# A change to a kernel

A Trainium2 kernel in raw Bass. Each change is traced through the code before it is run; then its result is given, and at the end why.

## The inputs

From the reference program:

~~~python
kernel_name = 'mk_metaformer_d1_conv_nchw512_r2_c18b30'
~~~

The reference program's inputs, by name, type and shape:

~~~text
x: float32 [8, 256, 32, 32]
L0_conv_qkv_w: float32 [768, 256, 1, 1]
L0_conv_agg_dw_w: float32 [768, 1, 5, 5]
L0_conv_agg_pw_w: float32 [768, 8, 1, 1]
L0_conv_proj_w: float32 [256, 512, 1, 1]
L0_conv_bn_gamma: float32 [256]
L0_conv_bn_beta: float32 [256]
L0_conv_bn_mean: float32 [256]
L0_conv_bn_var: float32 [256]
L0_ffn_router_w: float32 [11, 256]
L0_ffn_W1: float32 [6, 256, 341]
L0_ffn_b1: float32 [6, 341]
L0_ffn_W2: float32 [6, 341, 256]
L0_ffn_b2: float32 [6, 256]
~~~

## The kernel

This version passes the check below. Parts that the changes do not touch are left out, as marked.

~~~python
import numpy as np
from contextlib import ExitStack
import concourse.bass as bass
from concourse import mybir
F32 = mybir.dt.float32
F16 = mybir.dt.float16
U32 = mybir.dt.uint32
ALU = mybir.AluOpType
ACT = mybir.ActivationFunctionType
AX_X = mybir.AxisListType.X
P = 128
B, C, HH, WW = 8, 256, 32, 32
T = HH * WW
CT = C // P
QKV = 3 * C
QT = QKV // P
DIM = 8
TAPS = 5
E, F = 6, 341
FT = (E * F + P - 1) // P
NP_ = 11
CH = 512
NCH = T // CH
TT = T // P
HG = P // DIM
RD = P + HG
WB = 2
GB = 4
LAG = 3
X_SCALE, W_SCALE, G_SCALE = 256.0, 64.0, 16.0
LN_C_EPS, LN_T_EPS, ATT_EPS, BN_EPS = 1e-6, 1e-5, 1e-15, 1e-5
CENTER = (TAPS // 2) * TAPS + TAPS // 2
LAST_TAP = CENTER + 1
BASE_TAPS = [CENTER + TAPS, CENTER - TAPS, CENTER - 1, CENTER + 2 * TAPS, CENTER - 2 * TAPS, CENTER - 2,
             CENTER + TAPS + 1, CENTER - TAPS - 1]
def base_taps(first, m):
    return (0 if m < 2 else len(BASE_TAPS)) if first else 3
def tap_order(first, pair):
    skip = BASE_TAPS[:base_taps(first, 2 * pair)] + [CENTER, LAST_TAP]
    return [CENTER] + [t for t in range(TAPS * TAPS) if t not in skip] + [LAST_TAP, None]
def tap_ops(first, pair):
    return sum(2 * len(tap_order(first, p)) for p in range(pair))
def schedule(a, d, c, f):
    o = []
    features = iter(range(NCH * FT if f else 0))
    def second(n):
        o.append(("second", n))
        if n % FT == FT - 1:
            o.append(("final", n // FT))
    def ffn(k):
        for _ in range(k):
            n = next(features, None)
            if n is not None:
                o.append(("ffn", n))
                if n > 0:
                    o.append(("gsplit", n - 1))
                if n >= LAG:
                    second(n - LAG)
    def with_base(items):
        for item in items:
            o.append(item)
            o.extend(waiting[:at_a_time])
            del waiting[:at_a_time]
    def qkv(m):
        with_base(("qkv", m, ch) for ch in range(NCH))
    def agg(*ms):
        o.extend(("agg", m, ch) for m in ms for ch in range(NCH))
    first = d and not c
    waiting = [("base", 1, m, i) for m in range(2, QT) for i in range(base_taps(first, m))] if d else []
    at_a_time = 6 if first else 1
    def spread_out(items, every):
        for n, item in enumerate(items):
            o.append(item)
            if n % every == every - 1:
                ffn(1)
    if d:
        qkv(4)
        qkv(5)
    if a:
        o.extend([("squares", 0), ("sums", 0)])
    if a and not d:
        o.append(("weights", 0))
    if c:
        agg(4, 5)
        ffn(1)
        with_base([("kv", 1, 0), ("kv", 1, 1)])
        o.append(("mask", 1))
    if a:
        o.append(("stats", 0, 0))
    ffn(1)
    if a:
        o.extend([("stats", 0, 1), ("rnorm", 0)])
    if c:
        spread_out([("att", 1, t) for t in range(TT)], 2)
        o.append(("scale", 1))
    ffn(2)
    if a:
        o.extend([("rbc", 0, ch) for ch in range(NCH)] + [("apply", 0)])
    if a and not d:
        o.append(("weights", 1))
    if c:
        o.extend(("back", 1, ch, g) for ch in range(NCH) for g in range(2))
    ffn(1)
    if a:
        o.extend([("high", 0), ("low", 0)])
    if c:
        with_base(("proj", ch, m) for ch in range(NCH) for m in range(CT))
    ffn(1)
    if d:
        o.append(("relu_q",))
        spread_out([("tok", t) for t in range(2)], 2)
    if c:
        o.extend([("squares", 1), ("sums", 1)])
    if d:
        spread_out([("tok", t) for t in range(2, TT)], 2)
        with_base([("kv", 0, 0), ("kv", 0, 1)])
        o.append(("mask", 0))
    if c:
        o.extend([("stats", 1, 0), ("rnorm", 1)])
    ffn(1)
    if d:
        spread_out([("att", 0, t) for t in range(TT)], 2)
        o.append(("scale", 0))
    if c:
        o.extend([("rbc", 1, ch) for ch in range(NCH)] + [("apply", 1)])
    ffn(2)
    if d:
        o.extend(("back", 0, ch, g) for ch in range(NCH) for g in range(2))
    if c:
        o.extend([("high", 1), ("usum",), ("low", 1)])
    if a:
        qkv(0)
        qkv(1)
    if c:
        o.append(("logits",))
    ffn(1)
    o.extend(waiting)
    if d:
        agg(0, 1)
    waiting = [("base", 0, m, i) for m in range(2) for i in range(base_taps(not d, m))] if a else []
    ffn(2)
    if a:
        qkv(2)
    if d:
        with_base(("agg", m, ch) for m in (2, 3) for ch in range(NCH))
    o.extend(waiting)
    ffn(2)
    if c:
        o.append(("exp",))
    ffn(NCH * FT)
    if f:
        o.append(("gsplit", NCH * FT - 1))
        second(NCH * FT - LAG)
    for ch in range(NCH):
        if a:
            o.append(("qkv", 3, ch))
        if f:
            second(NCH * FT - LAG + 1 + ch)
    return o
BANKED = ("qkv", "agg", "kv", "stats", "rbc", "att", "back", "proj", "tok", "logits", "ffn")
def fills(order):
    return {it: n for n, it in enumerate([it for it in order if it[0] in BANKED])}
def past(s, k):
    return not isinstance(s, int) or s >= k
def build(nc, x, w_qkv, w_dw, w_pw, w_proj, bn, bn_rows, w_router, w1, b1, w2, b2, parts, out):
    with ExitStack() as ctx:
        def sb(name, shape, dt=F32):
            return ctx.enter_context(nc.sbuf_tensor(name, shape, dt))
        def sem(name):
            return ctx.enter_context(nc.semaphore(name))
        wqh, wql = (sb(n, [P, CT, QKV], F16) for n in ("wqh", "wql"))
        w1h, w1l = (sb(n, [P, CT, FT * P], F16) for n in ("w1h", "w1l"))
        w2h, w2l = (sb(n, [P, FT, C], F16) for n in ("w2h", "w2l"))
        wp = sb("wp", [P, 2 * CT, C])
        pw = sb("pw", [P, QT, P])
        dww = sb("dww", [P, QT, TAPS * TAPS])
        b1s = sb("b1s", [P, FT])
        b2s = sb("b2s", [P, CT, E])
        rws = sb("rws", [P, CT, NP_])
        pws = sb("pws", [P, FT + E, NP_])
        bnc = sb("bnc", [P, 4, CT])
        ident = sb("ident", [P, P])
        blk = sb("blk", [P, P])
        hm = sb("hm", [P, HG])
        mean_w = sb("mean_w", [P, P])
        spread = sb("spread", [P, P])
        iota11 = sb("iota11", [P, NP_])
        pbias = sb("pbias", [P, CT])
        xa = sb("xa", [P, CT, T])
        nrm = sb("nrm", [P, CT, T])
        xh, xl = (sb(n, [P, CT, T], F16) for n in ("xh", "xl"))
        yrs = [sb(f"yr{i}", [P, CT, T]) for i in range(2)]
        ths, tls = ([sb(f"{n}{i}", [P, CT, T], F16) for i in range(2)] for n in ("th", "tl"))
        rb = sb("rb", [P, T])
        qkvs = sb("qkvs", [P, QT, T])
        dwo = sb("dwo", [P, QT, T])
        qr = sb("qr", [P, 2, T])
        kt = sb("kt", [P, TT, 2, P])
        vt = sb("vt", [P, TT, 2, P + 2])
        ac = sb("ac", [P, 2, T])
        kvr = sb("kvr", [P, 2, P + 1])
        kvm = sb("kvm", [P, 2, RD])
        tapb = sb("tapb", [P, 2, T])
        den = sb("den", [P, TT, 2, HG])
        sum_b = sb("sum_b", [P, 2, CH])
        hb = sb("hb", [P, GB, CH])
        gh, gl = (sb(n, [P, GB, CH], F16) for n in ("gh", "gl"))
        st = [sb(f"st{i}", [P, 2, TT]) for i in range(2)]
        sv = [sb(f"sv{i}", [P, 4, TT]) for i in range(2)]
        mhalf = sb("mhalf", [P, TT])
        us = sb("us", [P, CT])
        lg = sb("lg", [P, 16])
        mx = sb("mx", [P, 8])
        ix = sb("ix", [P, 8], U32)
        rt = sb("rt", [P, 16])
        ex = sb("ex", [P, 16])
        wsel = sb("wsel", [P, 2, NP_])
        ewt = sb("ewt", [P, FT + E, NP_])
        ewr = sb("ewr", [P, FT + E])
        ews = [sb(f"ew{i}", [P, FT + E]) for i in range(2)]
        obt = sb("obt", [P, CT, E])
        ewg = [sb(f"ewg{i}", [P, FT + E]) for i in range(2)]
        obs = [sb(f"ob{i}", [P, CT]) for i in range(2)]
        w1r = dwo[:, 0:4, :].rearrange("p (k a) n -> p k (a n)", k=CT)
        wqr = dwo[:, 4:6, :].rearrange("p a n -> p (a n)")[:, 0:CT * QKV].rearrange("p (k n) -> p k n", k=CT)
        w2r = [yr[:].rearrange("p a (t n) -> p (a t) n", n=C) for yr in yrs]
        bnr = qr[:, :, 0:C]
        dacc = ctx.enter_context(nc.psum_tensor("dacc", [P, 2, T], F32))
        acc = ctx.enter_context(nc.psum_tensor("acc", [P, CT, CH], F32))
        wbk = [ctx.enter_context(nc.psum_tensor(f"wbk{i}", [P, CH], F32)) for i in range(WB)]
        wq_loaded = sem("wq_loaded")
        w1_loaded = sem("w1_loaded")
        bn_loaded = sem("bn_loaded")
        w_loaded = sem("w_loaded")
        x_loaded = sem("x_loaded")
        yr_loaded = sem("yr_loaded")
        w2_loaded = sem("w2_loaded")
        out_stored = sem("out_stored")
        mean_made = sem("mean_made")
        consts_made = sem("consts_made")
        setup_pool = sem("setup_pool")
        q_means = sem("q_means")
        w1_means = sem("w1_means")
        q_centred = sem("q_centred")
        w1_centred = sem("w1_centred")
        q_high = sem("q_high")
        w_high = sem("w_high")
        q_split = sem("q_split")
        weights_ready = sem("weights_ready")
        bn_root = sem("bn_root")
        setup_dve = sem("setup_dve")
        bank_filled = sem("bank_filled")
        bank_drained = sem("bank_drained")
        squared = [sem(f"squared{i}") for i in range(2)]
        summed = [sem(f"summed{i}") for i in range(2)]
        ln_chain = [sem(f"ln_chain{i}") for i in range(2)]
        diag_made = [sem(f"diag_made{i}") for i in range(2)]
        normed = [sem(f"normed{i}") for i in range(2)]
        high_made = [sem(f"high_made{i}") for i in range(2)]
        low_made = [sem(f"low_made{i}") for i in range(2)]
        taps = sem("taps")
        tap_scaled = sem("tap_scaled")
        tap_added = sem("tap_added")
        kvm_made = [sem(f"kvm_made{i}") for i in range(2)]
        rden_made = [sem(f"rden_made{i}") for i in range(2)]
        att_scaled = [sem(f"att_scaled{i}") for i in range(2)]
        q_relued = sem("q_relued")
        y_made = sem("y_made")
        u_made = sem("u_made")
        max_made = sem("max_made")
        exp_made = sem("exp_made")
        route = sem("route")
        g_high = sem("g_high")
        g_scaled = sem("g_scaled")
        g_low = sem("g_low")
        summed_up = sem("summed_up")
        acc_drained = sem("acc_drained")
        out_made = sem("out_made")
        ew_chain = sem("ew_chain")
        pool_gate = sem("pool_gate")
        dve_gate = sem("dve_gate")
        SEED = 4
        NB = CT * NCH
        ROUTE = 13
        block = ctx.enter_context(nc.Block())
        KINDS = [(1, 0, 0, 0), (1, 1, 0, 0), (1, 1, 1, 0), (1, 1, 1, 1), (0, 1, 1, 1), (0, 0, 1, 1), (0, 0, 0, 1)]
        FULL = KINDS[3]
        ORD = {k: schedule(*k) for k in KINDS}
        FIL = {k: fills(o) for k, o in ORD.items()}
        NF = {k: len(f) for k, f in FIL.items()}
        assert all(n % WB == 0 for n in NF.values()) and B % 2 == 0
        def tail(it):
            return min(NF[k] - (FIL[k][it] + 1) for k in KINDS[:4])
        def is_first(j):
            return isinstance(j, int) and j == 0
        def taps_done(j, pair):
            if is_first(j):
                return tap_ops(True, pair)
            return j * tap_ops(False, QT // 2) + (tap_ops(True, QT // 2) - tap_ops(False, QT // 2)
                                                  + tap_ops(False, pair))
        def base_done(j, m):
            def before(first, m):
                return sum(base_taps(first, i) for i in range(m))
            if is_first(j):
                return before(True, m)
            return j * before(False, QT) + (before(True, QT) - before(False, QT) + before(False, m))
        def drained_qkv(kind, base, d, m):
            if d == 1 and m < 4:
                return base - tail(("qkv", m, NCH - 1))
            return base + (FIL[kind]["qkv", m, NCH - 1] + 1)
        def clip(tap):
            dy, dx = tap // TAPS - TAPS // 2, tap % TAPS - TAPS // 2
            oy, iy, ny = max(0, -dy), max(0, dy), HH - abs(dy)
            ox, ix, nx = max(0, -dx), max(0, dx), WW - abs(dx)
            return (slice(oy, oy + ny), slice(ox, ox + nx)), (slice(iy, iy + ny), slice(ix, ix + nx))
        def run_steps(eng, step):
            base = 0
            for s in range(3):
                step(KINDS[s], s, s % 2, base)
                base += NF[KINDS[s]]
            pairs = (B - 4) // 2
            with eng.Fori(0, pairs) as it:
                step(FULL, it * 2 + 3, 1, it * (2 * NF[FULL]) + base)
                step(FULL, it * 2 + 4, 0, it * (2 * NF[FULL]) + (base + NF[FULL]))
            base += 2 * pairs * NF[FULL]
            for s in range(3 + 2 * pairs, B + 3):
                kind = KINDS[max(3, 4 + s - B)]
                step(kind, s, s % 2, base)
                base += NF[kind]
        @block.sync
        def _(sp):
            sp.dma_start(wqr, w_qkv.rearrange("(k p) n -> p k n", p=P)).then_inc(wq_loaded, 16)
            sp.dma_start(xa[:], x[0].rearrange("(k p) n -> p k n", p=P)).then_inc(x_loaded, 16)
            sp.dma_start(w1r, w1.rearrange("(k p) n -> p k n", p=P)).then_inc(w1_loaded, 16)
            sp.dma_start(rws[:], w_router.rearrange("(k p) n -> p k n", p=P)).then_inc(w1_loaded, 16)
            sp.dma_start(bnc[:], bn).then_inc(bn_loaded, 16)
            for i in range(2):
                sp.dma_start(bnr[:, i, :], bn_rows[i:i + 1, :].to_broadcast([P, C])).then_inc(bn_loaded, 16)
            sp.dma_start(wp[:], w_proj.rearrange("(k p) n -> p k n", p=P)).then_inc(bn_loaded, 16)
            for i in range(2):
                sp.dma_start(w2r[i], w2.rearrange("(i t p) n -> i p t n", p=P, i=2)[i]).then_inc(w2_loaded, 16)
            sp.dma_start(dww[:], w_dw.rearrange("(k p) n -> p k n", p=P)).then_inc(w_loaded, 16)
            for g in range(HG):
                sp.dma_start(pw[g * DIM:(g + 1) * DIM, :, :], w_pw.rearrange("i (m n) -> i m n", m=QT)
                             ).then_inc(w_loaded, 16)
            sp.dma_start(b2s[:], b2.rearrange("(k p) n -> p k n", p=P)).then_inc(w_loaded, 16)
            sp.dma_start(b1s[:], b1).then_inc(w_loaded, 16)
            sp.dma_start(pws[:], parts.rearrange("p (t n) -> p t n", n=NP_)).then_inc(w_loaded, 16)
            sp.wait_ge(weights_ready, 1)
            for i in range(2):
                sp.dma_start(yrs[i][:], x[i].rearrange("(k p) n -> p k n", p=P)).then_inc(yr_loaded, 16)
            def step(kind, s, par, base):
                if kind[0] and (not isinstance(s, int) or s < B - 1):
                    sp.wait_ge(normed[0], s * 2 + 2)
                    sp.dma_start(xa[:], x[bass.ds(s + 1, 1)].rearrange("o (k p) n -> p (o k) n", p=P)
                                 ).then_inc(x_loaded, 16)
                if kind[3]:
                    jf = s - 3
                    yr = yrs[1 - par]
                    for c in range(NCH):
                        sp.wait_ge(out_made, jf * NB + (SEED + (c + 1) * CT))
                        sp.dma_start(out[bass.ds(jf, 1), :, c * CH:(c + 1) * CH].rearrange("o (k p) n -> p (o k) n", p=P),
                                     yr[:, :, c * CH:(c + 1) * CH]).then_inc(out_stored, 16)
                    if not isinstance(s, int) or s <= B:
                        sp.wait_ge(out_stored, jf * (16 * NCH) + 16 * NCH)
                        sp.dma_start(yr[:], x[bass.ds(s - 1, 1)].rearrange("o (k p) n -> p (o k) n", p=P)
                                     ).then_inc(yr_loaded, 16)
# ... lines 368 to 370 left out
        def _(pe):
# ... lines 372 to 388 left out
            def step(kind, s, par, base):
# ... lines 390 to 394 left out
                for it in ORD[kind]:
# ... lines 396 to 479 left out
                    elif what == "logits":
                        pe.wait_ge(u_made, j * 2 + 2)
                        for k in range(CT):
                            last = nc.tensor.matmul(b[:, 0:NP_], us[:, k:k + 1].to_broadcast([P, P]), rws[:, k, :],
                                                    start=(k == 0), stop=(k == CT - 1))
                    elif what == "ffn":
                        f = it[1]
                        c, t = f // FT, f % FT
# ... lines 488 to 491 left out
            def split_product(dst, wh, wl, dh, dl, m, c):
                parts = [(w, d, k) for w, d in ((wh, dh), (wh, dl), (wl, dh)) for k in range(CT)]
                for i, (w, d, k) in enumerate(parts):
                    last = nc.tensor.matmul(dst, w[:, k, m * P:(m + 1) * P], d[:, k, c * CH:(c + 1) * CH],
                                            start=(i == 0), stop=(i == len(parts) - 1))
                return last
            def second(kind, jf, base, f):
                c, t = f // FT, f % FT
                pe.wait_ge(g_low, jf * (NCH * FT) + (f + 1))
                if t == 0:
                    pe.wait_ge(acc_drained, jf * NB + (SEED + c * CT))
                for m in range(CT):
                    for i, (w, d) in enumerate(((w2h, gh), (w2h, gl), (w2l, gh))):
                        last = nc.tensor.matmul(acc[:, m, :], w[:, t, m * P:(m + 1) * P], d[:, f % GB, :],
                                                start=(t == 0 and i == 0), stop=(t == FT - 1 and i == 2),
                                                skip_group_check=True)
                if t == FT - 1:
                    last.then_inc(summed_up, 1)
            run_steps(pe, step)
        @block.scalar
        def _(act):
            act.wait_ge(consts_made, 1)
            act.sem_inc(acc_drained, SEED)
            def step(kind, s, par, base):
# ... lines 516 to 521 left out
                for it in ORD[kind]:
# ... lines 523 to 555 left out
                    if what == "high":
                        L = it[1]
# ... lines 558 to 562 left out
                    if what == "gsplit":
                        f = it[1]
                        if f == 0:
                            act.wait_ge(route, jf * ROUTE + ROUTE)
                        act.wait_ge(bank_drained, base + (FIL[kind]["ffn", f] + 1))
                        w = ewg[1 - par][:, f % FT:f % FT + 1]
                        nc.scalar.activation(gh[:, f % GB, :], hb[:, f % GB, :], ACT.Copy, scale=w).then_inc(g_high, 1)
                        continue
                    if what == "squares":
                        L = it[1]
# ... lines 573 to 585 left out
                    if what == "usum":
# ... lines 587 to 592 left out
                        continue
                    if what == "exp":
                        act.wait_ge(max_made, j + 1)
                        nc.scalar.activation(ex[:, 0:NP_], lg[:, 0:NP_], ACT.Exp, bias=rt[:, 0:1],
# ... lines 597 to 667 left out
                    elif what == "logits":
                        last = nc.scalar.activation(lg[:, 0:NP_], b[:, 0:NP_], ACT.Copy)
                    elif what == "ffn":
                        f = it[1]
                        last = nc.scalar.activation(hb[:, f % GB, :], b[:], ACT.Gelu, bias=b1s[:, f % FT:f % FT + 1],
# ... lines 673 to 676 left out
        def _(pool):
            chain = [0]
            def after(ins):
                chain[0] += 1
                ins.then_inc(setup_pool, 1)
                pool.wait_ge(setup_pool, chain[0])
# ... lines 683 to 697 left out
                                 allow_small_or_imprecise_dtypes=True))
            nc.gpsimd.memset(ex[:], 0.0).then_inc(consts_made, 1)
            pool.sem_inc(out_made, SEED)
            def norm_sums(L, s, jj, src):
                if L == 0:
                    pool.wait_ge(x_loaded, jj * 16 + 16)
                else:
                    pool.wait_ge(y_made, jj * NB + NB)
                if past(s, 3):
                    pool.wait_ge(u_made, s * 2 - 4)
                nc.gpsimd.tensor_tensor(rb[:, :], src[:, 0, :], src[:, 1, :], ALU.add).then_inc(summed[L], 1)
                pool.wait_ge(squared[L], jj * 2 + 2)
                nc.gpsimd.tensor_tensor(nrm[:, 0, :], nrm[:, 0, :], nrm[:, 1, :], ALU.add).then_inc(summed[L], 1)
            def norm_scale(L, jj, eps, kind, base):
                pool.wait_ge(bank_drained, base + (FIL[kind]["stats", L, 1 - L] + 1))
                m, q = st[L][:, 0, :], st[L][:, 1, :]
                nc.gpsimd.tensor_tensor(sv[L][:, 0, :], m, m, ALU.mult).then_inc(ln_chain[L], 1)
                pool.wait_ge(ln_chain[L], jj * 4 + 1)
                nc.gpsimd.tensor_tensor(sv[L][:, 1, :], q, sv[L][:, 0, :], ALU.subtract).then_inc(ln_chain[L], 1)
                pool.wait_ge(ln_chain[L], jj * 4 + 2)
                pool.sem_inc(pool_gate, 1)
                nc.gpsimd.tensor_scalar(sv[L][:, 2, :], sv[L][:, 1, :], 1.0, eps, ALU.mult, ALU.add
                                        ).then_inc(ln_chain[L], 1)
                pool.wait_ge(ln_chain[L], jj * 4 + 3)
                nc.gpsimd.tensor_tensor(sv[L][:, 3, :], sv[L][:, 2, :], mhalf[:], ALU.pow).then_inc(ln_chain[L], 1)
                pool.wait_ge(ln_chain[L], jj * 4 + 4)
                nc.gpsimd.tensor_tensor(rb[:].rearrange("p (t n) -> p t n", n=P),
                                        ident[:].unsqueeze(1).to_broadcast([P, TT, P]),
                                        sv[L][:, 3, :].unsqueeze(2).to_broadcast([P, TT, P]),
                                        ALU.mult).then_inc(diag_made[L], 1)
            def norm_apply(L, src, kind, base):
                pool.wait_ge(bank_drained, base + (FIL[kind]["rbc", L, NCH - 1] + 1))
                for m in range(CT):
                    nc.gpsimd.tensor_tensor(nrm[:, m, :], src[:, m, :], rb[:, :], ALU.mult).then_inc(normed[L], 1)
            def mask_kv(h, kind, base):
                pool.wait_ge(bank_drained, base + (FIL[kind]["kv", h, 1] + 1))
                pool.sem_inc(pool_gate, 1)
                for g in range(2):
                    nc.gpsimd.tensor_tensor(kvm[:, g, 0:P], kvr[:, g, 0:P], blk[:], ALU.mult).then_inc(kvm_made[h], 1)
                    nc.gpsimd.tensor_scalar(kvm[:, g, P:RD], hm[:], kvr[:, g, P:P + 1], 0.0, ALU.mult, ALU.add
                                            ).then_inc(kvm_made[h], 1)
            def scale_att(h, jj):
                for c in range(NCH):
                    pool.wait_ge(rden_made[h], jj * 2 + (c + 1))
                    tl = slice(c * (CH // P), (c + 1) * (CH // P))
                    v = kt[:, tl].rearrange("p t g (h i) -> p (t g h) i", i=DIM)
                    r = den[:, tl].rearrange("p t g h -> p (t g h)").unsqueeze(2).to_broadcast([P, CH // P * 2 * HG, DIM])
                    nc.gpsimd.tensor_tensor(v, v, r, ALU.mult).then_inc(att_scaled[h], 1)
            def lows(L, jj, high, low):
                for m in range(CT):
                    pool.wait_ge(high_made[L], jj * 2 + (m + 1))
                    nc.gpsimd.tensor_tensor(low[:, m, :], nrm[:, m, :], high[:, m, :], ALU.subtract
                                            ).then_inc(low_made[L], 1)
            def step(kind, s, par, base):
                j = s - 2
                jf = s - 3
                for it in ORD[kind]:
                    what = it[0]
                    if what == "sums":
                        norm_sums(it[1], s, (s, j)[it[1]], (xa, yrs[par])[it[1]])
                    elif what == "base":
                        d, m, i = it[1:]
                        done = base_done(s - d, m)
                        pool.wait_ge(tap_scaled, done + (i + 1))
                        d3 = dwo[:, m, :].rearrange("p (y x) -> p y x", x=WW)
                        if i == 0:
                            pool.sem_inc(pool_gate, 1)
                            ins = nc.gpsimd.memset(d3[:, HH - 1:HH, :], 0.0)
                        else:
                            pool.wait_ge(tap_added, done + i)
                            (oy, ox), (iy, ix) = clip(BASE_TAPS[i])
                            t3 = tapb[:, i % 2, :].rearrange("p (y x) -> p y x", x=WW)
                            ins = nc.gpsimd.tensor_tensor(d3[:, oy, ox], d3[:, oy, ox], t3[:, iy, ix], ALU.add)
                        ins.then_inc(tap_added, 1)
                    elif what == "low":
                        L = it[1]
                        lows(L, (s, j)[L], (xh, ths[par])[L], (xl, tls[par])[L])
                    elif what == "rnorm":
                        norm_scale(it[1], (s, j)[it[1]], (LN_C_EPS, LN_T_EPS)[it[1]], kind, base)
                    elif what == "apply":
                        L = it[1]
                        norm_apply(L, (xa, yrs[par])[L], kind, base)
                    elif what == "mask":
                        mask_kv(it[1], kind, base)
                    elif what == "scale":
                        scale_att(it[1], s - 1 - it[1])
                    elif what == "proj":
                        c, m = it[1:]
                        if c == 0 and m == 0:
                            pool.wait_ge(yr_loaded, j * 16 + 16)
                        pool.wait_ge(bank_drained, base + (FIL[kind][it] + 1))
                        v = yrs[par][:, m, c * CH:(c + 1) * CH]
                        nc.gpsimd.tensor_tensor(v, v, sum_b[:, m, :], ALU.add).then_inc(y_made, 1)
                    elif what == "final":
                        c = it[1]
                        for m in range(CT):
                            pool.wait_ge(acc_drained, jf * NB + (SEED + c * CT + m + 1))
                            v = yrs[1 - par][:, m, c * CH:(c + 1) * CH]
                            nc.gpsimd.tensor_tensor(v, v, sum_b[:, m, :], ALU.add).then_inc(out_made, 1)
                    elif what == "gsplit":
                        f = it[1]
                        pool.wait_ge(g_high, jf * (NCH * FT) + (f + 1))
                        pool.sem_inc(pool_gate, 1)
                        nc.gpsimd.tensor_scalar(hb[:, f % GB, :], hb[:, f % GB, :], ewg[1 - par][:, f % FT:f % FT + 1],
                                                0.0, ALU.mult, ALU.add).then_inc(g_scaled, 1)
                        pool.wait_ge(g_scaled, jf * (NCH * FT) + (f + 1))
                        nc.gpsimd.tensor_tensor(gl[:, f % GB, :], hb[:, f % GB, :], gh[:, f % GB, :], ALU.subtract
                                                ).then_inc(g_low, 1)
            run_steps(pool, step)
        @block.vector
        def _(dve):
            dve.wait_ge(q_means, 1)
            for k in range(CT):
                nc.vector.tensor_tensor(wqr[:, k, 0:CH], wqr[:, k, 0:CH], wbk[0][:], ALU.subtract).then_inc(q_centred, 1)
                nc.vector.tensor_tensor(wqr[:, k, CH:QKV], wqr[:, k, CH:QKV], wbk[1][:, 0:QKV - CH], ALU.subtract
                                        ).then_inc(q_centred, 1)
            dve.wait_ge(bn_loaded, 64)
            nc.vector.tensor_scalar(bnr[:, 1, :], bnr[:, 1, :], BN_EPS, None, ALU.add).then_inc(setup_dve, 1)
            nc.vector.tensor_scalar(bnc[:, 3, :], bnc[:, 3, :], BN_EPS, None, ALU.add).then_inc(setup_dve, 1)
            dve.wait_ge(q_high, 1)
            nc.vector.scalar_tensor_tensor(out=wql[:], in0=wqr, scalar=W_SCALE, in1=wqh[:],
                                           op0=ALU.mult, op1=ALU.subtract).then_inc(q_split, 1)
            dve.wait_ge(w1_means, 1)
            for k in range(CT):
                nc.vector.tensor_tensor(w1r[:, k, :], w1r[:, k, :], dacc[:].rearrange("p a n -> p (a n)"), ALU.subtract
                                        ).then_inc(w1_centred, 1)
                nc.vector.tensor_tensor(rws[:, k, :], rws[:, k, :], acc[:, 0, 0:NP_], ALU.subtract
                                        ).then_inc(w1_centred, 1)
            dve.wait_ge(bn_root, 2)
            nc.vector.reciprocal(bnr[:, 1, :], bnr[:, 1, :]).then_inc(setup_dve, 1)
            nc.vector.reciprocal(bnc[:, 3, :], bnc[:, 3, :]).then_inc(setup_dve, 1)
            dve.wait_ge(setup_dve, 4)
            nc.vector.tensor_tensor(bnr[:, 0, :], bnr[:, 0, :], bnr[:, 1, :], ALU.mult).then_inc(setup_dve, 1)
            nc.vector.tensor_tensor(bnc[:, 0, :], bnc[:, 0, :], bnc[:, 3, :], ALU.mult).then_inc(setup_dve, 1)
            dve.wait_ge(setup_dve, 6)
            nc.vector.tensor_tensor(bnc[:, 2, :], bnc[:, 2, :], bnc[:, 0, :], ALU.mult).then_inc(setup_dve, 1)
            nc.vector.tensor_tensor(wp[:], wp[:], bnr[:, 0, :].unsqueeze(1).to_broadcast([P, 2 * CT, C]), ALU.mult
                                    ).then_inc(setup_dve, 1)
            dve.wait_ge(setup_dve, 7)
            nc.vector.tensor_tensor(pbias[:], bnc[:, 1, :], bnc[:, 2, :], ALU.subtract).then_inc(setup_dve, 1)
            dve.wait_ge(w_high, 1)
            nc.vector.scalar_tensor_tensor(out=w1l[:], in0=w1r, scalar=W_SCALE, in1=w1h[:],
                                           op0=ALU.mult, op1=ALU.subtract).then_inc(setup_dve, 1)
            dve.wait_ge(w_high, 3)
            for i in range(2):
                tl = slice(i * (FT // 2), (i + 1) * (FT // 2))
                nc.vector.scalar_tensor_tensor(out=w2l[:, tl], in0=w2r[i], scalar=W_SCALE, in1=w2h[:, tl],
                                               op0=ALU.mult, op1=ALU.subtract).then_inc(setup_dve, 1)
            dve.wait_ge(consts_made, 1)
            dve.wait_ge(w_loaded, 16 * (4 + HG))
            nc.vector.tensor_tensor(pw[:], pw[:], blk[:].unsqueeze(1).to_broadcast([P, QT, P]), ALU.mult
                                    ).then_inc(setup_dve, 1)
            dve.wait_ge(setup_dve, 13)
            nc.vector.memset(rt[:], 0.0).then_inc(weights_ready, 1)
            def rden_task(h, c, j, par, kind, base):
                dve.wait_ge(bank_drained, base + (FIL[kind]["att", h, (c + 1) * (CH // P) - 1] + 1))
                tl = slice(c * (CH // P), (c + 1) * (CH // P))
                nc.vector.reciprocal(den[:, tl], den[:, tl]).then_inc(rden_made[h], 1)
            def max_task(j, kind, base):
                dve.wait_ge(bank_drained, base + (FIL[kind]["logits",] + 1))
                dve.sem_inc(dve_gate, 1)
                nc.vector.max(mx[:], lg[:]).then_inc(route, 1)
                dve.wait_ge(route, j * ROUTE + 1)
                dve.sem_inc(dve_gate, 1)
                nc.vector.max_index(ix[:], mx[:], lg[:]).then_inc(route, 1)
                nc.vector.tensor_scalar(rt[:, 0:1], mx[:, 0:1], -1.0, None, ALU.mult).then_inc(max_made, 1)
            def route_task(j):
                dve.wait_ge(exp_made, j * 2 + 2)
                nc.vector.reciprocal(rt[:, 4:5], rt[:, 1:2]).then_inc(route, 1)
                dve.wait_ge(route, j * ROUTE + 3)
                nc.vector.tensor_scalar(rt[:, 6:8], rt[:, 2:4], rt[:, 4:5], None, ALU.mult, ALU.add,
                                        accum_out=rt[:, 8:9]).then_inc(route, 1)
                nc.vector.tensor_copy(rt[:, 12:14], ix[:, 0:2]).then_inc(route, 1)
                dve.wait_ge(route, j * ROUTE + 5)
                nc.vector.reciprocal(rt[:, 9:10], rt[:, 8:9]).then_inc(route, 1)
                dve.wait_ge(route, j * ROUTE + 6)
                nc.vector.tensor_scalar(rt[:, 10:12], rt[:, 6:8], rt[:, 9:10], None, ALU.mult).then_inc(route, 1)
                dve.wait_ge(route, j * ROUTE + 7)
                for i in range(2):
                    ins = nc.vector.tensor_scalar(wsel[:, i, :], iota11[:], rt[:, 12 + i:13 + i], rt[:, 10 + i:11 + i],
                                                  ALU.is_equal, ALU.mult)
                ins.then_inc(route, 1)
                dve.wait_ge(route, j * ROUTE + 8)
                nc.vector.tensor_tensor(wsel[:, 0, :], wsel[:, 0, :], wsel[:, 1, :], ALU.add).then_inc(route, 1)
                dve.wait_ge(route, j * ROUTE + 9)
            def ew_task(j, par):
                nc.vector.tensor_tensor(ewt[:], pws[:], wsel[:, 0, :].unsqueeze(1).to_broadcast([P, FT + E, NP_]),
                                        ALU.mult).then_inc(ew_chain, 1)
                dve.wait_ge(ew_chain, j * 2 + 1)
                nc.vector.reduce_sum(ewr[:], ewt[:], axis=AX_X).then_inc(ew_chain, 1)
                dve.wait_ge(ew_chain, j * 2 + 2)
                nc.vector.scalar_tensor_tensor(out=ews[par][:], in0=ewr[:], scalar=1e-6, in1=ewr[:],
                                               op0=ALU.is_gt, op1=ALU.mult).then_inc(route, 1)
                dve.wait_ge(route, j * ROUTE + 10)
                nc.vector.tensor_tensor(obt[:], b2s[:], ews[par][:, FT:FT + E].unsqueeze(1).to_broadcast([P, CT, E]),
                                        ALU.mult).then_inc(route, 1)
                dve.wait_ge(route, j * ROUTE + 11)
                nc.vector.reduce_sum(obs[par][:], obt[:], axis=AX_X).then_inc(route, 1)
                dve.wait_ge(route, j * ROUTE + 12)
                nc.vector.tensor_scalar(ewg[par][:], ews[par][:], G_SCALE, None, ALU.mult).then_inc(route, 1)
            TASKS = {44: (2, lambda *a: rden_task(1, 0, *a)), 47: (2, lambda *a: rden_task(1, 1, *a)),
                     104: (1, lambda *a: rden_task(0, 0, *a)), 107: (1, lambda *a: rden_task(0, 1, *a)),
                     128: (2, lambda j, p, k, b: max_task(j, k, b)),
                     136: (2, lambda j, p, k, b: (route_task(j), ew_task(j, p)))}
            def step(kind, s, par, base):
                j = s - 2
                if not kind[1]:
                    for t in sorted(TASKS):
                        stage, task = TASKS[t]
                        if kind[stage]:
                            task(j, par, kind, base)
                    return
                jj = s - 1
                first = is_first(jj)
                d = taps_done(jj, 0)
                n = 0
                for pair in range(QT // 2):
                    for tap in tap_order(first, pair):
                        for m in (2 * pair, 2 * pair + 1):
                            if n in TASKS and kind[TASKS[n][0]]:
                                TASKS[n][1](j, par, kind, base)
                            a3 = dacc[:, m % 2, :].rearrange("p (y x) -> p y x", x=WW)
                            o3 = dwo[:, m, :].rearrange("p (y x) -> p y x", x=WW)
                            i3 = qkvs[:, m, :].rearrange("p (y x) -> p y x", x=WW)
                            if not first or n > 1:
                                dve.wait_ge(taps, d + (n - 1))
                            if tap is None:
                                ins = nc.vector.tensor_copy(o3[:, :, WW - 1:WW], a3[:, :, WW - 1:WW])
                            elif tap == CENTER:
                                w = dww[:, m, tap:tap + 1]
                                if base_taps(first, m):
                                    dve.wait_ge(tap_added, base_done(jj, m + 1))
                                    ins = nc.vector.scalar_tensor_tensor(out=dacc[:, m % 2, :], in0=qkvs[:, m, :],
                                                                         scalar=w, in1=dwo[:, m, :],
                                                                         op0=ALU.mult, op1=ALU.add)
                                else:
                                    dve.wait_ge(bank_drained, drained_qkv(kind, base, 1, m))
                                    ins = nc.vector.tensor_scalar(dacc[:, m % 2, :], qkvs[:, m, :], w, None, ALU.mult)
                            else:
                                (oy, ox), (iy, ix) = clip(tap)
                                dst = o3 if tap == LAST_TAP else a3
                                ins = nc.vector.scalar_tensor_tensor(
                                    out=dst[:, oy, ox], in0=i3[:, iy, ix], scalar=dww[:, m, tap:tap + 1],
                                    in1=a3[:, oy, ox], op0=ALU.mult, op1=ALU.add)
                            ins.then_inc(taps, 1)
                            n += 1
            run_steps(dve, step)
def partition_table():
    partitions = [(6,), (5, 1), (4, 2), (4, 1, 1), (3, 3), (3, 2, 1), (3, 1, 1, 1), (2, 2, 2), (2, 2, 1, 1),
                  (2, 1, 1, 1, 1), (1, 1, 1, 1, 1, 1)]
    w = np.zeros((NP_, E), np.float32)
    for i, part in enumerate(partitions):
        for k, size in enumerate(part):
            w[i, k] = size / 6
    table = np.zeros((P, FT + E, NP_), np.float32)
    for t in range(FT):
        for p in range(P):
            f = t * P + p
            if f < E * F:
                table[p, t] = w[:, f // F]
    table[:, FT:] = w.T[None]
    return table.reshape(P, (FT + E) * NP_)
def kernel(x, L0_conv_qkv_w, L0_conv_agg_dw_w, L0_conv_agg_pw_w, L0_conv_proj_w, L0_conv_bn_gamma, L0_conv_bn_beta,
           L0_conv_bn_mean, L0_conv_bn_var, L0_ffn_router_w, L0_ffn_W1, L0_ffn_b1, L0_ffn_W2, L0_ffn_b2):
    import concourse.bacc as bacc
    from concourse.bass_utils import run_bass_kernel_spmd
    def by_part(a):
        a = np.asarray(a)
        return a.reshape(C // DIM, 3, DIM, -1).transpose(1, 0, 2, 3).reshape(QKV, -1)
    w1 = np.zeros((C, FT * P), np.float32)
    w1[:, :E * F] = np.asarray(L0_ffn_W1).transpose(1, 0, 2).reshape(C, E * F)
    b1 = np.zeros((FT * P,), np.float32)
    b1[:E * F] = np.asarray(L0_ffn_b1).reshape(-1)
    w2 = np.zeros((FT * P, C), np.float32)
    w2[:E * F] = np.asarray(L0_ffn_W2).reshape(E * F, C)
    gamma, beta, mean, var = (np.asarray(a) for a in (L0_conv_bn_gamma, L0_conv_bn_beta, L0_conv_bn_mean,
                                                      L0_conv_bn_var))
    arrays = {
        "x": np.asarray(x).reshape(B, C, T),
        "w_qkv": by_part(L0_conv_qkv_w).T,
        "w_dw": by_part(L0_conv_agg_dw_w),
        "w_pw": by_part(L0_conv_agg_pw_w).T,
        "w_proj": np.asarray(L0_conv_proj_w).reshape(C, 2 * C).T,
        "bn": np.stack([gamma, beta, mean, var]).reshape(4, CT, P).transpose(2, 0, 1),
        "bn_rows": np.stack([gamma, var]),
        "w_router": np.asarray(L0_ffn_router_w).T,
        "w1": w1,
        "b1": b1.reshape(FT, P).T,
        "w2": w2,
        "b2": np.asarray(L0_ffn_b2).T,
        "parts": partition_table(),
    }
    arrays = {n: np.ascontiguousarray(a) for n, a in arrays.items()}
    nc = bacc.Bacc("TRN2", target_bir_lowering=False, num_devices=1, dynamic_dma_scratch_size=1024)
    args = [nc.dram_tensor(n, a.shape, F32, kind="ExternalInput").ap() for n, a in arrays.items()]
    out = nc.dram_tensor("out", (B, C, T), F32, kind="ExternalOutput").ap()
    build(nc, *args, out)
    r = run_bass_kernel_spmd(nc, [arrays], core_ids=[0])
    return np.asarray(r.results[0]["out"]).reshape(B, C, HH, WW)
~~~

## The check

Each version is built for the chip and then run in the instruction-level simulator with its race detector on. The run must end, and the outputs must be finite and agree with the reference within bounds. A version can fail by a data race, a semaphore race, a deadlock, NaN or inf, wrong values, a read of memory that it has not written, or a refusal by the build. The simulator fills memory that was never written with NaN and refuses most reads of bytes that still belong to an earlier tile.

## Change 1, to the kernel above

~~~diff
--- before.py
+++ after.py
@@ -83,7 +83,9 @@
     if c:
         agg(4, 5)
         ffn(1)
+        at_a_time = 2
         with_base([("kv", 1, 0), ("kv", 1, 1)])
+        at_a_time = 1
         o.append(("mask", 1))
     if a:
         o.append(("stats", 0, 0))
@@ -141,12 +143,12 @@
     ffn(2)
     if a:
         qkv(2)
+    ffn(0)
+    if c:
+        o.append(("exp",))
     if d:
         with_base(("agg", m, ch) for m in (2, 3) for ch in range(NCH))
     o.extend(waiting)
-    ffn(2)
-    if c:
-        o.append(("exp",))
     ffn(NCH * FT)
     if f:
         o.append(("gsplit", NCH * FT - 1))
@@ -897,7 +899,7 @@
                 nc.vector.tensor_scalar(ewg[par][:], ews[par][:], G_SCALE, None, ALU.mult).then_inc(route, 1)
             TASKS = {44: (2, lambda *a: rden_task(1, 0, *a)), 47: (2, lambda *a: rden_task(1, 1, *a)),
                      104: (1, lambda *a: rden_task(0, 0, *a)), 107: (1, lambda *a: rden_task(0, 1, *a)),
-                     128: (2, lambda j, p, k, b: max_task(j, k, b)),
+                     136: (2, lambda j, p, k, b: max_task(j, k, b)),
                      136: (2, lambda j, p, k, b: (route_task(j), ew_task(j, p)))}
             def step(kind, s, par, base):
                 j = s - 2
~~~

### Trace

1. The hunks in order.
- In `schedule`, `at_a_time` becomes 2 around `with_base([("kv", 1, 0), ("kv", 1, 1)])` and returns to 1. This shifts `("base", 1, m, i)` items, which touch `dwo`, `tapb`, `tap_scaled` and `tap_added`.
- `ffn(2)` after `qkv(2)` becomes `ffn(0)`, and `("exp",)` moves ahead of `agg` for m = 2, 3. This touches `ex`, `rt`, `lg`, `max_made`, `exp_made` and the bank order.
- In the vector block, the `TASKS` key of `max_task` changes from 128 to 136. This touches `mx`, `ix`, `rt`, `route` and `max_made`.

2. Does `with_base` see the new value? It reads `at_a_time` from the enclosing `schedule` on each item. In a step with c, `first = d and not c` is false, so the value was already 1. With d, `waiting` holds 3 items for each of m = 2..5, 12 in all. The emission becomes kv, base, base, kv, base, base: four items instead of two. `proj` takes 4 more, kv 0 takes 2 and the rest drain in `o.extend(waiting)` at the latest. The sequence of base items is unchanged, so `base_done(s - d, m) + (i + 1)` still counts correctly.

3. Can an earlier base item overwrite `dwo[:, m]` too soon? The first item still follows `("kv", 1, 0)`. Items for m = 4 begin at the seventh, after `agg(4, 5)` of the same step, and m = 2, 3 were read by `agg` in the step before. The scalar branch of `base` is left out, so its own waits are not judged. On GpSimd `pool.wait_ge(tap_scaled, done + (i + 1))` and `pool.wait_ge(tap_added, done + i)` still pace the items.

4. Does removing two ffn items lose work or shift banks? `ffn(NCH * FT)` later drains the iterator, so every `("ffn", n)` with its `gsplit` and `second` remains. NF[kind] keeps its value, since only positions change, and the parity assert still holds. `FIL` is recomputed, and `tail` takes a minimum over `KINDS[:4]`, so `base - tail(...)` stays at or below `base` and asks for the latest needed drain. No count breaks here.

5. Is the earlier `exp` position sound in itself? It follows `("logits",)`, whose drain writes `lg`; the Scalar wait is `act.wait_ge(max_made, j + 1)`. Its only requirement is that Vector posts `max_made`, so the source of that increment decides.

6. Who increments `max_made`? The vector block is printed whole, and the increment is on `nc.vector.tensor_scalar(rt[:, 0:1], mx[:, 0:1], -1.0, ...).then_inc(max_made, 1)` inside `max_task`. The dictionary now reads `136: (2, ... max_task ...)` followed by `136: (2, ... (route_task(j), ew_task(j, p)))`. A Python dict literal with a repeated key keeps the last value. The `max_task` entry is therefore gone, and `TASKS` has keys 44, 47, 104, 107 and 136.

7. Does the drain path without kind[1] rescue it? `for t in sorted(TASKS)` walks the same five keys, so `max_task` is not issued there either.

8. Run by hand: s = 0 and s = 1 have c = 0, so no `exp` is present and stage 2 tasks are skipped. At s = 2 the kind is (1, 1, 1, 0), j = 0. Scalar reaches `exp` and waits for `max_made` >= 1; the value is 0. At n = 136 Vector enters `route_task(0)` and waits for `exp_made` >= 2. The setup code shown on Vector adds nothing to `max_made`. Scalar cannot pass, so Vector cannot pass.

9. Is there a second, independent block? `route` should reach 13 per image: `max_task` 2, then the route and ew work 11. Without the first two, the reciprocal to `rt[:, 4:5]` would bring `route` to 1, and `dve.wait_ge(route, j * ROUTE + 3)` wants 3. Vector would stop even if `exp_made` arrived. The Trainium skill, in "Debugging Trainium Hangs", names an unsatisfiable semaphore wait as a usual cause of a kernel-level hang.

10. Could another fault come first? Stale `mx`/`ix` would be read only in or after the blocked work: `ix` is read after the `route` wait of 3, and `rt[:, 0:1]` by the blocked `exp`. The schedule moves of steps 2 to 4 show no failing count. The forecast is a certain hang in step s = 2, with Scalar waiting on `max_made` and Vector waiting on `exp_made`.

Verdict before the run: it deadlocks (chance of passing: 1 in 100).

### Result

The version deadlocked.

~~~text
DeadlockException: Deadlock detected!
simulate(): machine quiescent with 64 timeline(s) still parked — deadlock:
  core 0 I-11579: parked on SemWait { wait: SyncWait { sync_type: semaphore, id: 150, ant_name: Some("exp_made"), wait_mode: sem_ge_imm, wait_value: Some(2), wait_reg: None }, receive_overhead_ns: 7 }
  core 0 I-13584: parked on SemWait { wait: SyncWait { sync_type: semaphore, id: 131, ant_name: Some("normed0"), wait_mode: sem_ge_reg, wait_value: None, wait_reg: Some("SP_tmp_102") }, receive_overhead_ns: 0 }
  core 0 I-6327: parked on SemWait { wait: SyncWait { sync_type: semaphore, id: 149, ant_name: Some("max_made"), wait_mode: sem_ge_imm, wait_value: Some(1), wait_reg: None }, receive_overhead_ns: 8 }
[cut]
~~~

## Trying a fix

Step 6 found it: the second key 136 discards max_task. The cut message agrees: I-6327 lacks max_made 1, I-11579 lacks exp_made 2; the normed0 wait is likely downstream. The repair must issue max_task before route_task; one joint entry keeps the change's position 136.

~~~diff
--- before.py
+++ after.py
@@ -900,6 +900,5 @@
             TASKS = {44: (2, lambda *a: rden_task(1, 0, *a)), 47: (2, lambda *a: rden_task(1, 1, *a)),
                      104: (1, lambda *a: rden_task(0, 0, *a)), 107: (1, lambda *a: rden_task(0, 1, *a)),
-                     136: (2, lambda j, p, k, b: max_task(j, k, b)),
-                     136: (2, lambda j, p, k, b: (route_task(j), ew_task(j, p)))}
+                     136: (2, lambda j, p, k, b: (max_task(j, k, b), route_task(j), ew_task(j, p)))}
             def step(kind, s, par, base):
                 j = s - 2
~~~

The tuple issues max_task first, so max_made reaches j + 1, exp can run, and route again gains 13 per image. The branch without kind[1] already ran these tasks back to back. Vector reaches n = 136 without needing anything scheduled after exp: the base items for m = 4, 5 precede it. The remaining risk is an ordering in left-out Scalar lines upset by the earlier base items or exp, which seems small. Chance of passing: 90 in 100.

The patched version passed the check.

The patch cures the fault: `max_task` is issued again, and both schedule hunks pass with it, though no run tested either alone; the patched version was not run on a chip. It adds no wait that the kernel before the change lacked. It keeps the change's position 136 and gives up the eight tap operations, n = 128 to 135, that stood between `max_task` and `route_task` before the change. No other key repeats in `TASKS`.

## Why change 1 failed

A Python dict literal that repeats a key keeps only the last value; the rule comes from the language, and the kernel adds no test for it. Before the change the distinct keys 128 and 136 kept both tasks. A chip would hang as well, since the only printed increment of `max_made` is in `max_task`, which is never issued, and the run ended with the wait for 1 unmet; the Trainium skill, in "Debugging Trainium Hangs", lists unsatisfiable waits as a cause.

The trace in hindsight. The trace's forecast was right, and step 6 decided it, with step 8 giving both parked values.

Step 1 is false in that the second hunk touches the bank order: `exp` is not in `BANKED`, and the moved ffn items still come after `agg`, so the order of the fills and `FIL` stay as they were.

Step 2 is false in "kv 0 takes 2 and the rest drain": `qkv(4)` and `qkv(5)` already emit 4 of the 12 items, kv 1 takes 4 and `proj` 4, so kv 0 takes none and nothing of them is left for the extend. Step 3 is false in "The first item still follows `("kv", 1, 0)`": it follows `("qkv", 4, 0)`. Its seventh-item claim for m = 4 holds.

The patched version keeps both schedule hunks, and its pass bears out in the simulator the conclusion of steps 2 to 5 that they break nothing. The second block of step 9 would hold even if `exp_made` arrived, but it has the same root, the missing task, and it went with the repair. Step 3 left Scalar's hidden `base` branch unjudged; the run covered it.

To carry over. When entries of a dict keyed by issue position are renumbered, check that all keys stay distinct, and for an entry that is overwritten list every semaphore it increments and who waits on it.
